# A change to a kernel

A Trainium2 kernel in Tile. Each change is traced through the code before it is run; then its result is given, and at the end why.

## The inputs

From the reference program:

~~~python
kernel_name = 'mk_seq_postln_d2_jaxref_r4_2a3e0e'
~~~

The reference program's inputs, by name, type and shape:

~~~text
L0_attn_x: float32 [8, 512, 256]
L0_attn_Wq: float32 [256, 256]
L0_attn_Wk: float32 [256, 256]
L0_attn_Wv: float32 [256, 256]
L0_attn_Wo: float32 [256, 256]
L0_ffn_w_red: float32 [256, 16]
L0_ffn_wg: float32 [8, 16]
L0_ffn_W1: float32 [8, 256, 512]
L0_ffn_b1: float32 [8, 512]
L0_ffn_W2: float32 [8, 512, 256]
L0_ffn_b2: float32 [8, 256]
L1_attn_qkv_w: float32 [256, 768]
L1_attn_qkv_b: float32 [768]
L1_attn_rq_w: float32 [256, 64]
L1_attn_rq_b: float32 [64]
L1_attn_rkv_w: float32 [256, 128]
L1_attn_rkv_b: float32 [128]
L1_attn_rout_w: float32 [64, 256]
L1_attn_rout_b: float32 [256]
L1_attn_out_w: float32 [256, 256]
L1_attn_out_b: float32 [256]
L1_attn_gl_w: float32 [16, 1]
L1_attn_gr_w: float32 [16, 1]
L1_ffn_ln_g: float32 [256]
L1_ffn_ln_b: float32 [256]
L1_ffn_bn_g: float32 [256]
L1_ffn_bn_b: float32 [256]
L1_ffn_bn_mean: float32 [256]
L1_ffn_bn_var: float32 [256]
L1_ffn_Wr: float32 [256, 8]
L1_ffn_br: float32 [8]
L1_ffn_W_down: float32 [8, 256, 64]
L1_ffn_b_down: float32 [8, 64]
L1_ffn_W_up: float32 [8, 64, 256]
L1_ffn_b_up: float32 [8, 256]
~~~

## The kernel

This version passes the check below. Parts that the changes do not touch are left out, as marked.

~~~python
from contextlib import ExitStack
import numpy as np
import concourse.bass as bass
import concourse.tile as tile
from concourse import mybir
from concourse.masks import make_identity
from concourse._compat import with_exitstack
F32 = mybir.dt.float32
BF16 = mybir.dt.bfloat16
I32 = mybir.dt.int32
AF = mybir.ActivationFunctionType
ALU = mybir.AluOpType
AX = mybir.AxisListType
PSUM = bass.MemoryType.PSUM
P = 128
S = 512
NT = S // P
D = 256
NC = D // P
HD = 16
E = 8
# ... lines 22 to 28 left out
LD = 64
# ... lines 30 to 45 left out
def postln_d2_kernel(ctx: ExitStack, tc: tile.TileContext, a, out):
    nc = tc.nc
    nb = a["x"].shape[0]
    assert nb == B
    const = ctx.enter_context(tc.tile_pool(name="const", bufs=1))
    wts = ctx.enter_context(tc.tile_pool(name="wts", bufs=1))
    tok = ctx.enter_context(tc.tile_pool(name="tok", bufs=3))
    feat = ctx.enter_context(tc.tile_pool(name="feat", bufs=4))
    tmp = ctx.enter_context(tc.tile_pool(name="tmp", bufs=4))
    ppool = ctx.enter_context(tc.tile_pool(name="ppool", bufs=4))
    qkp = ctx.enter_context(tc.tile_pool(name="qkp", bufs=3))
# ... lines 57 to 59 left out
    dram = ctx.enter_context(tc.tile_pool(name="dram", bufs=2, space=bass.MemoryType.DRAM))
    small = ctx.enter_context(tc.tile_pool(name="small", bufs=2))
# ... lines 62 to 71 left out
    def bank_f():
        return ps_f.tile([P, S], F32, tag="f", name="bank_f")
    def load(shape, src, name, pool=wts):
        t = pool.tile(shape, F32, tag=name, name=name)
        nc.sync.dma_start(t, src)
        return t
    def rows(ap):
        return ap.rearrange("(c p) n -> p c n", p=P)
# ... lines 80 to 85 left out
    ident = const.tile([P, P], F32, tag="ident", name="ident")
    make_identity(nc, ident)
    def load_xT(b):
        t = feat.tile([P, NC, S], F32, tag="f", name="xT")
        nc.sync.dma_start(t, rows(a["xT"][b]))
        return t
    xTs = {0: load_xT(0)}
    wqkv0 = wts.tile([P, NC, 3 * D], F32, tag="wqkv", name="wqkv0")
    wq0, wk0, wv0 = (wqkv0[:, :, i * D : (i + 1) * D] for i in range(3))
    nc.scalar.dma_start(wq0, rows(a["wqT"]))
    nc.scalar.dma_start(wk0, rows(a["wkT"]))
    rot = load([P, P], a["c_rot"], "rot")
    def lasting(name):
        return rowp.tile([P, 2 * (D + 1)], F32, tag="row", name=name)
    cos, sin, maskc = (lasting(name)[:, 0:S] for name in ("cos", "sin", "maskc"))
    nc.scalar.dma_start(cos, a["c_cos"])
    nc.sync.dma_start(sin, a["c_sin"])
    pm = load([P, 4], a["c_pm"], "pm")
# ... lines 104 to 110 stand in the diff
    tri = load([P, P], a["c_tri"], "tri")
    iotak = load([P, NSLOT + 1], a["c_iotak"][:, 0 : NSLOT + 1], "iotak")
    tid = load([P, 2, B * NT], a["c_tid"], "tid")
    ce = load([P, E], a["c_ce"], "ce")
    ecell = load([P, 1], a["c_ecell"], "ecell")
    bounds = load([P, 2, NC], a["c_bounds"], "bounds")
    padrow = load([P, NSLOT], a["c_padrow"], "padrow")
    maskw = load([P, 2 * P], a["c_maskw"], "maskw")
    maskw0 = load([P, P], a["c_maskw0"], "maskw0")
    neghalf = const.tile([P, 1], F32, tag="neghalf", name="neghalf")
    nc.gpsimd.memset(neghalf, -0.5)
    vps = []
    for i in range(2):
        vp = const.tile([P, NT, D // HD, 2 * HD], F32, tag=f"vp{i}", name=f"vp{i}")
        nc.gpsimd.memset(vp, 1.0)
        vps.append(vp)
    mxs = []
    for g in range(2):
        mx = const.tile([P, NT, 4, 2 * HD], F32, tag=f"mx{g}", name=f"mx{g}")
# ... lines 130 to 135 left out
    for i in range(2):
        den_d.append(dram.tile([2, 4, S], F32, tag=f"den{i}", name=f"den{i}", bufs=1))
        rec = dram.tile([2, 4, 2, S], F32, tag=f"rec{i}", name=f"rec{i}", bufs=1)
        for par in range(2):
# ... lines 140 to 147 left out
    lists = const.tile([P, NC, P], F32, tag="lists", name="lists")
    nc.gpsimd.memset(lists, 0.0)
    iotab = const.tile([P, P], BF16, tag="iotab", name="iotab")
    places = tmp.tile([P, S], F32, tag="t", name="places")[:, 0:P]
    nc.sync.dma_start(places, a["c_iotak"])
    nc.vector.tensor_copy(iotab, places)
    iotac = const.tile([P, NC * P], BF16, tag="iotac", name="iotac")
# ... lines 155 to 160 left out
    def rsqrt(x, n):
        nc.gpsimd.tensor_tensor(x, x, neghalf.to_broadcast([P, n]), ALU.pow)
    def rsqrt_eps(dst, src, n):
        nc.vector.tensor_scalar(dst, src, EPS, None, ALU.add)
        rsqrt(dst, n)
    waiting = []
# ... lines 167 to 177 stand in the diff
            cost = next(gen)
        except StopIteration:
            queue.remove(gen)
            return
        if cost == SIDE:
# ... lines 183 to 202 stand in the diff
                step(aside[0])
                continue
            awake = [gen for gen in awake if gen not in side]
            if debt[0] <= 0 or not awake:
                break
            turn[0] += 1
            step(awake[len(awake) > 1 and turn[0] % turns[0] == 0])
    def finish(gen, seq, what):
        before = debt[0]
        while what not in seq:
            step(gen)
# ... lines 214 to 219 stand in the diff
            pt = bank_f()
            for t in range(NT):
                nc.tensor.transpose(
# ... lines 223 to 229 stand in the diff
                dst_ps, w[:, kc, col : col + m], xT[:, kc, :],
                start=(kc == 0), stop=(kc == NC - 1),
            )
    class Layernorm:
        def __init__(self, dst, src, eps=None, twice=False):
# ... lines 235 to 238 left out
            self.factor = None
            if twice:
                self.factor = small.tile([P, NT], F32, tag="factor", name="factor", bufs=3)
# ... lines 242 to 260 left out
        def apply(self, lo=0, hi=NT):
            for t in range(lo, hi):
# ... lines 263 to 269 left out
                nc.scalar.activation(
                    self.dst[:, t, :], self.src[:, t, :], AF.Identity,
                    bias=self.nm[:, t : t + 1], scale=self.rs[:, t : t + 1],
                )
            if self.factor is not None:
                rsqrt(self.factor[:, lo:hi], hi - lo)
    def values(vp, w, col, xT):
        for tt in range(NT // 2):
            ps = bank_f()
            for i in range(2):
                t = 2 * tt + i
                for kc in range(NC):
                    nc.tensor.matmul(
                        ps[:, i * D : (i + 1) * D], xT[:, kc, t * P : (t + 1) * P],
                        w[:, kc, col : col + D], start=(kc == 0), stop=(kc == NC - 1),
                    )
            sv = ps.rearrange("p (t g u d) -> p t g u d", t=2, u=2, d=HD)
            dv = vp[:, 2 * tt : 2 * tt + 2].rearrange("p t (g u) d -> p t g u d", u=2)
            for u in range(2):
                dst, src = dv[:, :, :, u, u * HD : (u + 1) * HD], sv[:, :, :, u, :]
# ... lines 290 to 296 stand in the diff
            seq, g, unit = work
            qk, par = seq["qk"][g // 2], g % 2
            pair = u if side == 0 else 1 - u
            mine = [bank_s() if side == 0 else bank_w() for _ in range(2)]
            banks.append(mine)
            at = 0
            for i, t in enumerate(unit):
                x0, nx = lay["keys" if side == 0 else "queries"][t]
                for j in range(2):
                    st = slice(64 * pair + 32 * j, 64 * pair + 32 * j + 32)
                    products.append((
                        i, mine[j][:, at : at + nx], qk[st, side, par, t * P : (t + 1) * P],
# ... lines 309 to 314 stand in the diff
                    nc.tensor.matmul(dst, lhsT, rhs, start=True, stop=True, skip_group_check=True)
        if top is not None:
            seq, g, unit = top
            mx, col = mxs[g % 2], HD * (1 - g % 2)
            mine = banks.pop(0)
            for j in range(2):
                at = 0
                for qt in unit:
                    nk = lay["keys"][qt][1]
                    junk = junkp.tile([P, S], BF16, tag="junk", name="junk")
                    nc.vector.tensor_tensor_reduce(
                        out=junk[:, 0:nk], in0=mine[j][:, at : at + nk], in1=lay["mask"](nk),
# ... lines 327 to 329 left out
                    at += nk
        if low is None:
            return None
        seq, g, unit = low
        mine = banks.pop(0)
        n = sum(lay["queries"][kt][1] for kt in unit)
# ... lines 336 to 338 left out
        for view, pattern, base, ck in lay["select"](unit, pT):
            nc.gpsimd.affine_select(
                view, view, pattern, ALU.is_ge, 0.0, base=base, channel_multiplier=ck
            )
# ... lines 343 to 348 stand in the diff
                mt[:, qt * P : (qt + 1) * P], mxs[par][:, qt].rearrange("p s r -> p (s r)"), ident
            )
        q = seq["qk"][c][:, 0, par, :]
        nc.vector.scalar_tensor_tensor(q, mt, -1.0, q, ALU.mult, ALU.add)
    def weighted(lay, seq, g, unit, pts, av):
        c, par = g // 2, g % 2
# ... lines 355 to 360 stand in the diff
                    seq["values"][:, kt, 8 * c + 2 * s + par, :], pts[s // 2][:, s % 2, at : at + nq],
                    start=(kt == 0), stop=(kt == lay["last"]), skip_group_check=True,
                )
            at += nq
    def normalise(lay, seq, c, ev):
        den, rec = den_d[c], rec_d[c]
        for par in range(2):
            nc.sync.dma_start(den[par], ev[16 * (1 - par) :: 32, par, :])
# ... lines 369 to 371 left out
        def reciprocals():
            rc = evp.tile([P, 2, S], F32, tag="rc", name="rc", bufs=1)
            parts.append(rc)
            nc.vector.tensor_scalar(dn, dn, 1e-30, lay["double"], ALU.max, ALU.mult)
            nc.vector.reciprocal(dn, dn)
            for par in range(2):
                nc.sync.dma_start(
                    rec[par, :, par, :].rearrange("s (h k) -> s h k", k=64),
                    dn[32 * par : 32 * par + 32, :],
                )
                nc.sync.dma_start(
# ... lines 383 to 393 stand in the diff
            if lay["bias"] is None:
                nc.vector.tensor_tensor(o, ev[:, 0, :], ev[:, 1, :], ALU.add)
            else:
                nc.vector.scalar_tensor_tensor(
# ... lines 398 to 407 stand in the diff
            seqs[b] = {"done": 0}
            gen = prepare(b, seqs[b])
            queue.append(gen)
            return gen
        nu = len(lay["k_units"])
# ... lines 413 to 416 left out
        def end(b):
            ending[b] = conclude(b, seqs[b])
            queue.append(ending[b])
        def maxima(i):
# ... lines 421 to 424 left out
            finish(ready[b], seqs[b], g // 2)
            return seqs[b], g, lay["q_units"][k]
        late = []
        def products():
# ... lines 429 to 434 stand in the diff
            nc.scalar.copy(seq["ev"][:, g % 2, :], av)
            if g % 2 == 1:
                normalise(lay, seq, g // 2, seq["ev"])
        def first():
            for i in range(nu + 1):
                for u in range(2):
                    scores(lay, maxima(i), None, u)
                    yield
            take_max(seqs[0], 0)
        def follow():
            for i, (n, k) in enumerate(steps):
                advance(i, n, k)
            products()
            if lay["third"]:
                drain()
            else:
                end(nb - 1)
        def advance(i, n, k):
# ... lines 453 to 455 left out
            if k == 0 and g == 0:
# ... lines 457 to 460 left out
                seq["oT"] = feat.tile([P, NC, S], F32, tag="f", name="oT")
# ... lines 462 to 468 left out
            third = late and lay["third"]
# ... lines 470 to 482 left out
    def project_residual(oT, w, x, pairs=range(NT // 2)):
        for tt in pairs:
            ps = bank_f()
# ... lines 486 to 495 left out
    def first_argmax(dl, oh, n):
# ... lines 497 to 502 left out
        if oh is not None:
            nc.vector.tensor_tensor(oh, io, mn.unsqueeze(2).to_broadcast([P, n, E]), ALU.is_equal)
        return mn
    def indirect(out, out_index, in_, in_index):
        return nc.gpsimd.indirect_dma_start(
            out=out, in_=in_,
            out_offset=out_index if out_index is None else bass.IndirectOffsetOnAxis(ap=out_index, axis=0),
            in_offset=in_index if in_index is None else bass.IndirectOffsetOnAxis(ap=in_index, axis=0),
        )
    seqs0, seqs1 = {}, {}
    lay0 = {
        "last": 2, "third": False, "first": 0.6, "double": 1.0, "bias": None,
        "mask": lambda nk: maskc[:, S - nk :],
        "keys": [(0, (qt + 1) * P) for qt in range(NT)],
        "queries": [(kt * P, S - kt * P) for kt in range(NT)],
        "q_units": [(3,), (2, 0), (1,)], "k_units": [(0,), (1, 3), (2,)],
        "select": lambda unit, pT: [
            (pT[:, :, at : at + P], [[0, 2], [1, P]], 0, -1)
            for at in ((0, S - P) if len(unit) > 1 else (0,))
        ],
# ... lines 523 to 529 stand in the diff
        nc.sync.dma_start(seq["x"], tokens(a["x"][b]))
        seq["qk"] = []
        for c in range(NC):
            if c == 1 and b % 2 == 0:
                qk = w2[:, :, E - 2 : E, :].rearrange("p (a u) e d -> p a u (e d)", a=2)
            else:
                qk = qkp.tile([P, 2, 2, S], F32, tag="qk", name="qk")
            seq["qk"].append(qk)
            for j, (w, scale) in enumerate(((wq0, QSCALE), (wk0, 1.0))):
                ps = bank_f()
                project_T(ps, w, c * P, xT)
                raw = tmp.tile([P, S], F32, tag="t", name="raw")
# ... lines 542 to 548 stand in the diff
                nc.vector.tensor_tensor(rs, rp, sin, ALU.mult)
                yield 0.9
                yield SIDE
                nc.vector.tensor_tensor(rs, rs, rc, ALU.add)
                for par in range(2):
                    if j == 0:
                        nc.gpsimd.tensor_scalar(
                            qk[:, j, par, :], rs, pm[:, par : par + 1], 1.0, ALU.mult, ALU.mult
                        )
                    else:
                        nc.gpsimd.tensor_scalar(
                            qk[:, j, par, :], rs, pm[:, par : par + 1], pm[:, 2 + par : 3 + par],
# ... lines 561 to 564 left out
            if c == 0:
                yield from values(vps[b % 2], wv0, 0, xT)
# ... lines 567 to 573 stand in the diff
        wgn = small.tile([E, 1], F32, tag="wgn", name="wgn")
        nc.vector.tensor_reduce(wgn, wgsq, AX.X, ALU.add)
        half = small.tile([E, 1], F32, tag="half", name="half")
        nc.gpsimd.memset(half, 0.5)
# ... lines 578 to 587 stand in the diff
            if e < E - 2:
                nc.sync.dma_start(w2[:, :, e, :], rows(a["W2"][e]))
        if b == nb - 2:
            for e in range(E - 2, E):
                nc.sync.dma_start(w2[:, :, e, :], rows(a["W2"][e]))
    def layer0_conclude(b, seq):
        x1 = seq["x"]
# ... lines 595 to 620 stand in the diff
        nc.vector.tensor_reduce(mx, lgv, AX.X, ALU.max)
        dl = small.tile([P, NT, E], F32, tag="dl", name="dl", bufs=1)
        nc.vector.tensor_tensor(dl, lgv, mx.unsqueeze(2).to_broadcast([P, NT, E]), ALU.subtract)
        ex = small.tile([P, NT, E], F32, tag="ex", name="ex", bufs=1)
# ... lines 625 to 631 stand in the diff
        nc.vector.reciprocal(seq["rows"][:, :, D], den)
        nc.sync.dma_start(tokens(x1d[b * S : (b + 1) * S, :]), seq["rows"])
        ohf = oh.rearrange("p t e -> p (t e)")
        rk = bank_f()
        for i, w in enumerate((tri, ones)):
            nc.tensor.matmul(
                rk[:, i * NT * E : (i + 1) * NT * E], w, ohf, start=True, stop=True,
                skip_group_check=True,
# ... lines 640 to 648 left out
            base[:, b * NT : (b + 1) * NT, :], ALU.add,
        )
# ... lines 651 to 657 stand in the diff
        col = small.tile([P, NT], F32, tag="col", name="col")
        nc.vector.tensor_copy(col, ki)
# ... lines 660 to 664 left out
        for tt in range(NT // 2):
            yield SIDE
            hot = hotp.tile([P, 2, 4 * P], BF16, tag="hot", name="hot")
            hots.append(hot)
            for i in range(2):
                t = 2 * tt + i
# ... lines 671 to 674 left out
                    )
                nc.vector.tensor_scalar(
# ... lines 677 to 683 stand in the diff
                hot, i = hots[t // 2], t % 2
                for k in range(2):
                    nc.tensor.matmul(
                        lt[:, c * P : (c + 1) * P], hot[:, i, (2 + c) * P : (3 + c) * P],
                        hot[:, i, k * P : (k + 1) * P], start=(t == 0 and k == 0),
                        stop=(t == NT - 1 and k == 1), skip_group_check=True,
# ... lines 690 to 693 left out
        if b + 1 >= nb - 1:
            yield from layer0_listing(b + 1 - (nb - 1))
    listed = {}
    early = const.tile([P, NC], F32, tag="early", name="early")
    chosen = const.tile([P, NC], F32, tag="chosen", name="chosen")
    def layer0_listing(stage):
# ... lines 700 to 702 left out
            both = small.tile([P, E], F32, tag="both", name="both")
# ... lines 704 to 720 left out
        for i in range(2 * NC - 1):
            nc.vector.tensor_tensor(
# ... lines 723 to 729 stand in the diff
        sl = small.tile([P, 2, NC], F32, tag="sl", name="sl")
        nc.vector.scalar_tensor_tensor(
# ... lines 732 to 737 left out
        sel = small.tile([P, NC, n], F32, tag="sel", name="sel", bufs=1)
        for c in range(NC):
# ... lines 740 to 746 stand in the diff
                nc.tensor.matmul(
                    at[0:m, i * P : i * P + n], ecell if i else lists[:, c, :], sel[:, c, :],
                    start=(c == 0), stop=(c == NC - 1), skip_group_check=True,
                )
        gi = const.tile([P, n], I32, tag=f"gi{stage}", name=f"gi{stage}")
        nc.vector.tensor_scalar(gi, at[:, 0:n], -1.0, 0.0, ALU.add, ALU.max)
        no = small.tile([P, n], F32, tag="no", name="no")
        nc.vector.scalar_tensor_tensor(
            no, at[:, 0:n], 0.0, padrow[:, first : first + n], ALU.is_equal, ALU.mult
        )
        si = const.tile([P, n], I32, tag=f"si{stage}", name=f"si{stage}")
        nc.vector.scalar_tensor_tensor(si, at[:, 0:n], -1.0, no, ALU.add, ALU.add)
        ei = const.tile([1, n], I32, tag=f"ei{stage}", name=f"ei{stage}")
        nc.vector.tensor_copy(ei, at[0:1, P : P + n])
        listed[stage] = gi, si, ei
        yield 0.4
    def layer0_slots(w1, w2, beside):
        b2b = qkp.tile([P, 2, 2, S], F32, tag="qk", name="b2b").rearrange("p a b (u d) -> p (a b u) d", d=D)
        nc.sync.dma_start(b2b, a["b2"].unsqueeze(0).to_broadcast([P, E, D]))
# ... lines 766 to 783 left out
        def gathered(j):
            pt = bank_v()
# ... lines 786 to 791 left out
        def hidden(j):
            ps = pss[j] = [bank_s(), bank_w()]
# ... lines 794 to 801 left out
        def activated(j):
            h, g, ps = hgs[j][:, 0, :], hgs[j][:, 1, :], pss[j]
            for hc in range(NHC):
                nc.tensor.transpose(ps[1][:, hc * P : (hc + 1) * P], h[:, hc * P : (hc + 1) * P], ident)
            for hc in range(NHC):
                nc.scalar.activation(
                    g[:, hc * P : (hc + 1) * P], ps[1][:, hc * P : (hc + 1) * P], AF.Gelu,
                    bias=b1c[:, hc, bass.ds(es[j], 1)],
# ... lines 810 to 839 left out
        for j in range(NSLOT + 3):
# ... lines 841 to 844 left out
            if j < NSLOT:
                expert(j)
# ... lines 847 to 853 stand in the diff
                outputs(j - 2)
            other(SHAREB)
# ... lines 856 to 864 left out
    lay1 = {
        "last": NT - 1, "third": True, "first": 1.0, "double": 2.0, "bias": None, "mask": lambda nk: maskw if nk > P else maskw0,
        "keys": [(0, P)] + [((qt - 1) * P, 2 * P) for qt in range(1, NT)],
# ... lines 868 to 871 left out
    def latent(xT, seq):
        pool = rem1.tile([P, NC, 2, NLAT], F32, tag="pool", name="pool", bufs=1)
        nc.vector.tensor_reduce(
            pool[:, :, 0, :], xT.rearrange("p c (l k) -> p c l k", k=S // NLAT), AX.X, ALU.add
        )
        nc.vector.tensor_copy(pool[:, :, 1, :], pool[:, :, 0, :])
# ... lines 878 to 884 stand in the diff
                ps[0:LD, 0:NLAT], rkvw[:, kc, 0:LD], pool[:, kc, 0, :],
                start=(kc == 0), stop=(kc == NC - 1),
            )
        for kc in range(NC):
            nc.tensor.matmul(
                ps[:, P : P + LD], pool[:, kc].rearrange("p u l -> p (u l)"),
                rkvw[:, kc, LD : 2 * LD], start=(kc == 0), stop=(kc == NC - 1),
                skip_group_check=True,
            )
        rk = rem1.tile([LD, NLAT], F32, tag="rk", name="rk", bufs=1)
        nc.scalar.activation(rk, ps[0:LD, 0:NLAT], AF.Identity, bias=rkb, scale=NLAT / S)
        rv = rem1.tile([P, LD], F32, tag="rv", name="rv", bufs=1)
        nc.vector.scalar_tensor_tensor(rv, ps[:, P : P + LD], NLAT / S, rvb, ALU.mult, ALU.add)
        nc.gpsimd.tensor_tensor(
            kbd[0:LD].rearrange("p (h l) -> p h l", l=NLAT), rk.unsqueeze(1).to_broadcast([LD, LH, NLAT]),
            latblk.unsqueeze(2).to_broadcast([LD, LH, NLAT]), ALU.mult,
        )
        rvbd = rem1.tile([P, 2, LD], F32, tag="rvbd", name="rvbd", bufs=1)
# ... lines 903 to 909 stand in the diff
            for i in range(2):
                t = 2 * tt + i
# ... lines 912 to 920 left out
            pl = tmp.tile([P, S], F32, tag="t", name="pl")
            pls.append(pl)
            p8 = pl.rearrange("p (h l) -> p h l", l=NLAT)
            nc.vector.tensor_tensor(
                p8, s8, mx.unsqueeze(2).to_broadcast([P, 2 * LH, NLAT]), ALU.subtract
# ... lines 926 to 928 left out
        for tt, pl in enumerate(pls):
# ... lines 930 to 933 left out
            nc.vector.reciprocal(den, den)
            if tt == 0:
                nc.vector.tensor_scalar(den[:, 0:LH], den[:, 0:LH], rowm[:, 1:2], None, ALU.mult)
# ... lines 937 to 943 stand in the diff
            for t in range(NT):
                nc.tensor.transpose(
                    tp[:, t * P : (t + 1) * P],
# ... lines 947 to 966 stand in the diff
            )
            yield 0.9
        seq["rem"] = rem
    fetched = {}
    def layer1_fetch(b):
        fetched[b] = (tok if b < 2 else tok1).tile(
            [P, NT, D], F32, tag="k" if b < 2 else "k1", name="x2"
        )
        nc.sync.dma_start(fetched[b], tokens(x2d[b * S : (b + 1) * S, :]))
    def layer1_prepare(b, seq):
# ... lines 977 to 983 stand in the diff
        seq["qk"] = []
        for c in range(NC):
            if c == 1 and b % 2 == 1:
                qk = rem1.tile([P, 2, 2, S], F32, tag="qk1", name="qk1", bufs=1)
            else:
                qk = qkp.tile([P, 2, 2, S], F32, tag="qk", name="qk")
            seq["qk"].append(qk)
            for j, scale in enumerate((qsc, pm)):
                ps = bank_f()
                project_T(ps, wqkv, j * D + c * P, xT)
                for par in range(2):
                    nc.scalar.activation(
                        qk[:, j, par, :], ps, AF.Identity,
                        bias=qkb[:, j, c, par : par + 1], scale=scale[:, par : par + 1],
# ... lines 998 to 1000 left out
            if c == 0:
                yield from values(vps[b % 2], wqkv, 2 * D, xT)
                seq["values"] = vps[b % 2]
# ... lines 1004 to 1010 stand in the diff
            nc.gpsimd.tensor_tensor(xv, xv, ob.unsqueeze(1).to_broadcast([P, 2, D]), ALU.add)
        yield from latent(xT, seq)
    def layer1_conclude(b, seq):
# ... lines 1014 to 1020 stand in the diff
            nc.tensor.matmul(z, gr, rem[:, c, :], start=False, stop=True)
            g = tmp.tile([P, S], F32, tag="t", name="g")
# ... lines 1023 to 1039 stand in the diff
                yield from project_residual(oT, wo1, x3, [tt])
# ... lines 1041 to 1047 stand in the diff
            pt = bank_f()
            for t in range(NT):
                nc.tensor.transpose(
                    pt[:, t * P : (t + 1) * P], zn[:, t, c * P : (c + 1) * P], ident
                )
            nc.scalar.activation(
# ... lines 1054 to 1060 stand in the diff
        zb = tmp.tile([P, S], F32, tag="t", name="zb")
        nc.vector.tensor_copy(
# ... lines 1063 to 1069 stand in the diff
                lg[:, 0:E], zb[:, kc * P : (kc + 1) * P], wr[:, kc, :], start=(kc == 0),
                stop=(kc == NC - 1),
# ... lines 1072 to 1078 stand in the diff
        ie = first_argmax(l1.unsqueeze(1), None, 1)
        ei = small.tile([P, 1], I32, tag="ei", name="ei")
        nc.vector.tensor_scalar(ei, ie, float(E), None, ALU.add)
        ex = small.tile([P, E], F32, tag="l1ex", name="l1ex")
# ... lines 1083 to 1090 stand in the diff
        nc.sync.dma_start(
            wd[:, :, 0:FH], a["W_down"][bass.ds(e, 1)].rearrange("e (c p) h -> p (e c) h", p=P)
        )
        nc.sync.dma_start(bd[0:FH, :], a["b_down"][bass.ds(e, 1)].rearrange("e h -> h e"))
# ... lines 1095 to 1101 stand in the diff
        nc.vector.scalar_tensor_tensor(gates[:, 1], factor, EPS, factor, ALU.mult, ALU.mult)
        ps = bank_f()
# ... lines 1104 to 1110 stand in the diff
            for i in range(2):
                t = 2 * tt + i
                nc.tensor.matmul(
                    ps[:, i * D : (i + 1) * D], hT[0 : FH + 1, t * P : (t + 1) * P], wu[0 : FH + 1, :],
                    start=True, stop=True,
                )
            for i in range(2):
                t = 2 * tt + i
                nc.vector.scalar_tensor_tensor(
                    y[:, t, :], ps[:, i * D : (i + 1) * D], gates[:, 0, t : t + 1], y[:, t, :],
                    ALU.mult, ALU.add,
                )
            yield 1.0
            if b == nb - 1:
# ... lines 1125 to 1131 stand in the diff
            for tt in range(NT // 2):
                t = slice(2 * tt, 2 * tt + 2)
                yield from norm.apply(t.start, t.stop)
                nc.sync.dma_start(tokens(out[b])[:, t], y[:, t])
        yield 0.0
# ... lines 1137 to 1141 left out
    qsc = const.tile([P, 2], F32, tag="qsc", name="qsc")
    qkb = const.tile([P, 2, NC, 2], F32, tag="qkb", name="qkb")
# ... lines 1144 to 1158 left out
    with (
        tc.tile_pool(name="experts", bufs=1) as experts, tc.tile_pool(name="hotp", bufs=2) as hotp,
    ):
        w1 = experts.tile([P, E, NC, HID], F32, tag="w1", name="w1")
        w2 = experts.tile([P, NHC, E, D], F32, tag="w2", name="w2")
        with tc.manual_schedule(engines=ORDERED):
# ... lines 1165 to 1170 left out
            wqkv = load([P, NC, 3 * D], rows(a["qkv_w"]), "wqkv")
            bqk = load([P, 2 * NC], column(a["qkv_b"][0 : 2 * D]), "bqk")
            layer0_slots(w1, w2, layer1_begin)
    w1p = ctx.enter_context(tc.tile_pool(name="w1p", bufs=1))
    tok1 = ctx.enter_context(tc.tile_pool(name="tok1", bufs=5))
    zt1 = ctx.enter_context(tc.tile_pool(name="zt1", bufs=2))
    rem1 = ctx.enter_context(tc.tile_pool(name="rem1", bufs=3))
    wo1 = load([P, NC, D], rows(a["out_w"]), "wo")
    def load1(shape, src, name):
        return load(shape, src, name, pool=w1p)
    bv = load1([P, NC], column(a["qkv_b"][2 * D : 3 * D]), "bv")
    rowm = load1([P, 2], a["c_rowm"], "rowm")
    rqw = load1([P, NC, LD], rows(a["rq_w"]), "rqw")
    rqb = load1([LD, 1], a["rq_b"].unsqueeze(1), "rqb")
    rkvw = load1([P, NC, 2 * LD], rows(a["rkv_w"]), "rkvw")
    rkb = load1([LD, 1], a["rkv_b"][0:LD].unsqueeze(1), "rkb")
    rvb = load1([P, LD], spread(a["rkv_b"][LD : 2 * LD], LD), "rvb")
    rq = w1p.tile([P, S], F32, tag="rq", name="rq")
    nc.sync.dma_start(rq[LD:P, :], a["c_block"])
    kbd = w1p.tile([P, LH * NLAT], F32, tag="kbd", name="kbd")
# ... lines 1191 to 1197 stand in the diff
    glr = w1p.tile([P, 2], F32, tag="glr", name="glr")
    for h in range(P // HD):
        nc.sync.dma_start(glr[h * HD : (h + 1) * HD, 0:1], a["gl_w"])
        nc.sync.dma_start(glr[h * HD : (h + 1) * HD, 1:2], a["gr_w"])
    lng = load1([P, NC], column(a["ln_g"]), "lng")
    lnb = load1([P, NC], column(a["ln_b"]), "lnb")
    bng = load1([P, NC], column(a["bn_g"]), "bng")
    bnb = load1([P, NC], column(a["bn_b"]), "bnb")
    bnm = load1([P, NC], column(a["bn_mean"]), "bnm")
    bnv = load1([P, NC], column(a["bn_var"]), "bnv")
    wr = load1([P, NC, E], rows(a["Wr"]), "wr")
    br = load1([P, E], spread(a["br"], E), "br")
    gl = w1p.tile([P, P], F32, tag="gl", name="gl")
    gr = w1p.tile([P, P], F32, tag="gr", name="gr")
    wd = w1p.tile([P, NC, FH + 1], F32, tag="wd", name="wd")
    nc.gpsimd.memset(wd[:, :, FH : FH + 1], 0.0)
    bd = w1p.tile([FH + 1, 1], F32, tag="bd", name="bd")
    nc.gpsimd.memset(bd[FH : FH + 1, :], 1.0)
    bna = w1p.tile([P, NC], F32, tag="bna", name="bna")
    bnc = w1p.tile([P, NC], F32, tag="bnc", name="bnc")
    lay1["bias"] = bv
    def layer1_constants():
# ... lines 1220 to 1227 left out
        nc.vector.tensor_tensor(bnc, bnb, bnc, ALU.subtract)
        nc.vector.tensor_scalar(bna, bna, 1.0 / S, None, ALU.mult)
        opened.append(True)
# ... lines 1231 to 1237 stand in the diff
    f = np.float32
    inv = (1.0 / np.power(f(10000.0), np.arange(0, HD, 2, dtype=f) / f(HD))).astype(f)
    ang = np.arange(S, dtype=f)[:, None] * inv[None, :]
    ang = np.tile(np.repeat(ang, 2, axis=1), (1, P // HD)).T
# ... lines 1242 to 1251 left out
    maskw0 = maskw[:, P:].copy()
    maskw0[0, 0] = 0.0
    odd = p % 32 >= HD
    one = np.stack([(p % 32) // 2 == HD // 2, p % 32 < 2], axis=1).astype(f)
    pm = np.concatenate([np.stack([~odd, odd], axis=1).astype(f), one], axis=1)
    block = np.arange(S)[None, :] // (S // NLAT) == np.arange(P - LD)[:, None]
# ... lines 1258 to 1318 left out
~~~

## The check

Each version is built for the chip and then run in the instruction-level simulator with its race detector on. The run must end, and the outputs must be finite and agree with the reference within bounds. A version can fail by a data race, a semaphore race, a deadlock, NaN or inf, wrong values, a read of memory that it has not written, or a refusal by the build. The simulator fills memory that was never written with NaN and refuses most reads of bytes that still belong to an earlier tile. Tile gives a tile its slot at its first write; tiles of one tag take their slots in the order in which the code first writes them, while other ready work may be reordered; a deadlock over slots is found when the kernel is built.

## Change 1, to the kernel above

~~~diff
--- before.py
+++ after.py
@@ -104,7 +104,9 @@
     nc.sync.dma_start(wv0, rows(a["wvT"]))
     nc.sync.dma_start(maskc, a["c_maskc"])
     wo0 = load([P, NC, D], rows(a["woT"]), "wo")
-    wred = load([P, NC, HD], rows(a["w_red"]), "wred")
+    wred = wts.tile([P, NC, 32], F32, tag="wred", name="wred")
+    nc.gpsimd.memset(wred, 0.0)
+    nc.sync.dma_start(wred[:, :, 0:HD], rows(a["w_red"]))
     wg = load([E, HD], a["wg"], "wg")
     iota8 = load([P, E], a["c_iota8"], "iota8")
     b1c = load([P, NHC, E], a["b1T"], "b1c")
@@ -167,11 +169,13 @@
     queue = []
     rest = {}
     side = set()
-    units = [0]
+    now = [0.0]
     debt = [0.0]
     turn, turns = [0], [2]
-    def later(units, fn):
-        waiting.append([units, fn])
+    def spent(us):
+        now[0] += us
+    def later(us, fn):
+        waiting.append([now[0] + us, fn])
     def step(gen):
         side.discard(gen)
         try:
@@ -183,20 +187,19 @@
             side.add(gen)
             return
         if isinstance(cost, tuple):
-            cost, n = cost
-            rest[gen] = units[0] + n
+            cost, us = cost
+            rest[gen] = now[0] + cost + us
+        spent(cost)
         debt[0] -= cost
     def other(share):
         for w in list(waiting):
-            w[0] -= 1
-            if w[0] <= 0:
+            if w[0] <= now[0]:
                 waiting.remove(w)
                 w[1]()
-        units[0] += 1
         debt[0] = min(debt[0] + share, 2.0 * share)
         beside = True
         while True:
-            awake = [gen for gen in queue if rest.get(gen, 0) <= units[0]]
+            awake = [gen for gen in queue if rest.get(gen, 0.0) <= now[0]]
             aside = [gen for gen in awake if gen in side]
             if beside and aside:
                 beside = False
@@ -214,6 +217,7 @@
         debt[0] = before
     def drain():
         while waiting or queue:
+            spent(2.0)
             other(2.0)
     def to_features(src, dst):
         for c in range(NC):
@@ -223,7 +227,7 @@
                     pt[:, t * P : (t + 1) * P], src[:, t, c * P : (c + 1) * P], ident
                 )
             nc.scalar.copy(dst[:, c, :], pt)
-            yield (0.8, 1) if c == NC - 1 else 0.8
+            yield (0.8, 2.0) if c == NC - 1 else 0.8
     def project_T(dst_ps, w, col, xT, m=P):
         for kc in range(NC):
             nc.tensor.matmul(
@@ -290,7 +294,7 @@
                 nc.scalar.copy(dst, src)
             yield 1.8
     def scores(lay, top, low, u):
-        products, banks = [], []
+        products, banks, columns = [], [], 0
         for side, work in enumerate((top, low)):
             if work is None:
                 continue
@@ -309,6 +313,8 @@
                         qk[st, 1 - side, par, x0 : x0 + nx],
                     ))
                 at += nx
+            columns = max(columns, at)
+        spent(1.06 / S * columns)
         for i in range(2):
             for part, dst, lhsT, rhs in products:
                 if part == i:
@@ -343,6 +349,7 @@
         return pT
     def take_max(seq, g):
         c, par = g // 2, g % 2
+        spent(0.6)
         mt = bank_f()
         for qt in range(NT):
             nc.tensor.transpose(
@@ -355,6 +362,7 @@
         at = 0
         for kt in unit:
             q0, nq = lay["queries"][kt]
+            spent(0.86 / S * nq)
             for s in range(4):
                 nc.tensor.matmul(
                     av[32 * s : 32 * s + 32, q0 : q0 + nq],
@@ -383,11 +391,11 @@
                     rc[:, par, :],
                     rec[par].rearrange("s z q -> (s z) q").unsqueeze(1).to_broadcast([8, 16, S]),
                 )
-            later(3, product)
+            later(6.0, product)
         def product():
             rc = parts[0]
             nc.gpsimd.tensor_tensor(ev[:, 0, :], ev[:, 0, :], rc[:, 0, :], ALU.mult)
-            later(2, total)
+            later(3.0, total)
         def total():
             rc, o = parts[0], seq["oT"][:, c, :]
             nc.vector.tensor_tensor(ev[:, 1, :], ev[:, 1, :], rc[:, 1, :], ALU.mult)
@@ -398,10 +406,51 @@
                     o, ev[:, 0, :], lay["bias"][:, c : c + 1], ev[:, 1, :], ALU.add, ALU.add
                 )
                 nc.vector.memset(o[:, 0:1], 0.0)
-            later(2 if lay["third"] else 1, done)
+            later(2.5, done)
         def done():
             seq["done"] += 1
-        later(3, reciprocals)
+        later(6.5, reciprocals)
+    def normalise_last(lay, seq, g, av):
+        c, par = g // 2, g % 2
+        if par == 0:
+            seq["tok"] = qkp.tile([P, 2, 2, S], F32, tag="qk", name="tok").rearrange(
+                "p a b s -> p (a b s)"
+            )
+        sums = small.tile([P, NT, 4], F32, tag="sums", name="sums")
+        copy = seq["tok"][:, S : 2 * S]
+        o = seq["tok"][:, 0:S].rearrange("p (t s r) -> p t s r", t=NT, s=4)
+        nc.scalar.copy(copy, av)
+        def over():
+            pt = bank_f()
+            spent(0.6)
+            for t in range(NT):
+                nc.tensor.transpose(
+                    pt[:, t * P : (t + 1) * P], copy[:, t * P : (t + 1) * P], ident
+                )
+            pv = pt.rearrange("p (t s r) -> p t s r", t=NT, s=4)
+            nc.vector.tensor_scalar(
+                sums, pv[:, :, :, HD * (1 - par)], 1e-30, lay["double"], ALU.max, ALU.mult
+            )
+            nc.vector.reciprocal(sums, sums)
+            at = slice(HD * par, HD * par + HD)
+            nc.vector.tensor_tensor(
+                o[:, :, :, at], pv[:, :, :, at],
+                sums.unsqueeze(3).to_broadcast([P, NT, 4, HD]), ALU.mult,
+            )
+            if par == 1:
+                later(2.5, back)
+        def back():
+            pt = bank_f()
+            spent(0.6)
+            for t in range(NT):
+                nc.tensor.transpose(
+                    pt[:, t * P : (t + 1) * P], seq["tok"][:, t * P : (t + 1) * P], ident
+                )
+            oT = seq["oT"][:, c, :]
+            nc.scalar.activation(oT, pt, AF.Identity, bias=lay["bias"][:, c : c + 1])
+            nc.gpsimd.memset(oT[:, 0:1], 0.0)
+            seq["done"] += 1
+        later(2.0, over)
     def attention(lay, seqs, prepare, conclude, usual):
         groups = [(b, g) for b in range(nb) for g in range(4)]
         def begin(b):
@@ -429,6 +478,9 @@
             seq, g, unit, pts, av = late.pop()
             weighted(lay, seq, g, unit, pts, av)
             if unit is not lay["k_units"][-1]:
+                return
+            if lay["third"] and seq is seqs.get(nb - 1) and g >= 2:
+                normalise_last(lay, seq, g, av)
                 return
             if g % 2 == 0:
                 seq["ev"] = evp.tile([P, 2, S], F32, tag="ev", name="ev")
@@ -523,7 +575,7 @@
     }
     def layer0_prepare(b, seq):
         while b not in xTs:
-            yield 0.0, 1
+            yield 0.0, 0.5
         xT = xTs.pop(b)
         seq["rows"] = tok.tile([P, NT, D + 1], F32, tag="k", name="x_sb")
         seq["x"] = seq["rows"][:, :, 0:D]
@@ -542,7 +594,7 @@
                 nc.scalar.activation(raw, ps, AF.Copy, scale=scale)
                 rc = tmp.tile([P, S], F32, tag="t", name="rcos")
                 nc.gpsimd.tensor_tensor(rc, raw, cos, ALU.mult)
-                yield 1.8, 1
+                yield 1.8, 2.0
                 rp = bank_f()
                 nc.tensor.matmul(rp, rot, raw, start=True, stop=True)
                 rs = tmp.tile([P, S], F32, tag="t", name="rsin")
@@ -567,7 +619,7 @@
                 seq["values"] = vps[b % 2]
         if b + 1 < nb:
             xTs[b + 1] = load_xT(b + 1)
-    wgT = const.tile([HD, E], F32, tag="wgT", name="wgT")
+    wgT = const.tile([P, E], F32, tag="wgT", name="wgT")
     def router_rows():
         wgsq = small.tile([E, HD], F32, tag="wgsq", name="wgsq")
         nc.vector.tensor_tensor(wgsq, wg, wg, ALU.mult)
@@ -578,10 +630,13 @@
         nc.gpsimd.tensor_tensor(wgn, wgn, half, ALU.pow)
         nc.vector.tensor_scalar(wgn, wgn, 1e-4, None, ALU.max)
         nc.vector.reciprocal(wgn, wgn)
-        nc.vector.tensor_scalar(wgsq, wg, wgn, None, ALU.mult)
+        wide = tmp.tile([P, S], F32, tag="t", name="wide")[0:E, 0:P]
+        nc.vector.memset(wide, 0.0)
+        for t in range(NT):
+            nc.vector.tensor_scalar(wide[:, 32 * t : 32 * t + HD], wg, wgn, None, ALU.mult)
         wgps = bank_f()
-        nc.tensor.transpose(wgps[0:HD, 0:E], wgsq, ident[0:E, 0:E])
-        nc.vector.tensor_copy(wgT, wgps[0:HD, 0:E])
+        nc.tensor.transpose(wgps[:, 0:E], wide, ident[0:E, 0:E])
+        nc.vector.tensor_copy(wgT, wgps[:, 0:E])
     def load_experts(b):
         for e in range(2 * b, min(2 * b + 2, E)):
             nc.sync.dma_start(w1[:, e], rows(a["W1"][e]))
@@ -595,26 +650,32 @@
         if b == 0:
             router_rows()
         while seq["done"] < NC:
-            yield 0.0, 1
+            yield 0.0, 0.5
         yield from project_residual(seq["oT"], wo0, x1)
         norm = Layernorm(x1, x1)
         yield from norm.statistics()
-        yield 0.0, 2
+        yield 0.0, 4.5
         yield from norm.apply()
-        yield 0.0, 2
+        yield 0.0, 3.0
         load_experts(b)
         xT = feat.tile([P, NC, S], F32, tag="f", name="x1T")
         yield from to_features(x1, xT)
         xr = bank_f()
-        project_T(xr[0:HD, :], wred, 0, xT, HD)
+        for kc in range(NC):
+            for t in range(NT):
+                nc.tensor.matmul(
+                    xr[32 * t : 32 * t + 32, 0:P], wred[:, kc, :], xT[:, kc, t * P : (t + 1) * P],
+                    start=(kc == 0), stop=(kc == NC - 1), skip_group_check=True,
+                )
         xr_sb = tmp.tile([P, S], F32, tag="t", name="xr_sb")
-        nc.scalar.copy(xr_sb[0:HD, :], xr[0:HD, :])
-        yield 1.8, 1
+        nc.scalar.copy(xr_sb[:, 0:P], xr[:, 0:P])
+        yield 0.9, 2.0
         lg = bank_f()
         for t in range(NT):
+            g = slice(32 * t, 32 * t + HD)
             nc.tensor.matmul(
-                lg[:, t * E : (t + 1) * E], xr_sb[0:HD, t * P : (t + 1) * P], wgT,
-                start=True, stop=True,
+                lg[:, t * E : (t + 1) * E], xr_sb[g, 0:P], wgT[g, :], start=True, stop=True,
+                skip_group_check=True,
             )
         lgv = lg[:, 0 : NT * E].rearrange("p (t e) -> p t e", e=E)
         mx = small.tile([P, NT], F32, tag="lmx", name="lmx")
@@ -625,7 +686,7 @@
         nc.scalar.activation(ex, dl, AF.Exp)
         oh = small.tile([P, NT, E], F32, tag="oh", name="oh")
         expert_of = first_argmax(dl, oh, NT)
-        yield 0.8, 1
+        yield 0.8, 3.0
         yield SIDE
         den = small.tile([P, NT], F32, tag="rden", name="rden")
         nc.vector.tensor_reduce(den, ex, AX.X, ALU.add)
@@ -651,7 +712,7 @@
         nc.vector.tensor_tensor(rank, rank, oh, ALU.mult)
         place = small.tile([P, NT], F32, tag="place", name="place")
         nc.vector.tensor_reduce(place, rank, AX.X, ALU.add)
-        yield 0.6, 1
+        yield 0.6
         ki = small.tile([P, NT], I32, tag="ki", name="ki")
         nc.vector.tensor_copy(ki, place)
         nc.vector.tensor_scalar(ki, ki, P - 1, None, ALU.bitwise_and)
@@ -677,7 +738,7 @@
                     hot[:, i, 2 * P : (2 + n) * P], iotac[:, 0 : n * P], cell[:, t : t + 1], None,
                     ALU.is_equal,
                 )
-        yield 0.0, 1
+        yield 0.0, 3.0
         lt = bank_f()
         for c in range(n):
             for t in range(NT):
@@ -723,7 +784,7 @@
                 mf[:, 2 * NC + i + 1 : 2 * NC + i + 2], mf[:, 2 * NC + i : 2 * NC + i + 1],
                 mf[:, i : i + 1], ALU.add,
             )
-        yield 0.1, 1
+        yield 0.1, 3.0
         r = bank_f()
         nc.tensor.matmul(r[:, 0 : 2 * NC], tri, mf[:, 0 : 2 * NC], start=True, stop=False)
         nc.tensor.matmul(r[:, 0 : 2 * NC], ones, mf[:, 2 * NC :], start=False, stop=True)
@@ -740,7 +801,7 @@
             nc.vector.tensor_scalar(
                 sel[:, c, :], iotak[:, 1 : n + 1], slot[:, c : c + 1], None, ALU.is_equal
             )
-        yield 0.3, 1
+        yield 0.3, 3.0
         at = bank_f()
         for i, m in ((0, P), (1, 1)):
             for c in range(NC):
@@ -847,7 +908,9 @@
                 hidden(j)
             if j + 1 < NSLOT:
                 gathered(j + 1)
+            spent(2.0)
             other(SHAREB)
+            spent(2.0)
             if 0 <= j - 1 < NSLOT:
                 activated(j - 1)
             if 0 <= j - 2 < NSLOT:
@@ -878,7 +941,7 @@
         ps = bank_f()
         project_T(ps[0:LD, :], rqw, 0, xT, LD)
         nc.scalar.activation(rq[0:LD, :], ps[0:LD, :], AF.Identity, bias=rqb, scale=QSCALE)
-        yield 1.8, 1
+        yield 1.8, 2.0
         ps = bank_f()
         for kc in range(NC):
             nc.tensor.matmul(
@@ -903,7 +966,7 @@
         nc.gpsimd.tensor_tensor(
             rvbd, rv.unsqueeze(1).to_broadcast([P, 2, LD]), rvblk, ALU.mult
         )
-        yield 1.0, 2
+        yield 1.0, 4.0
         pls = []
         for tt in range(NT // 2):
             sc = bank_f()
@@ -937,7 +1000,7 @@
             nc.gpsimd.tensor_tensor(
                 p8, p8, den.unsqueeze(2).to_broadcast([P, 2 * LH, NLAT]), ALU.mult
             )
-            yield (0.0, 2) if tt == 1 else 0.0
+            yield (0.0, 5.0) if tt == 1 else 0.0
         plT = rem1.tile([P, 2, S], F32, tag="plT", name="plT", bufs=1)
         for i in range(2):
             tp = bank_f()
@@ -947,20 +1010,21 @@
                     pls[t // 2][:, (t % 2) * D + i * P : (t % 2) * D + (i + 1) * P], ident,
                 )
             nc.scalar.copy(plT[:, i, :], tp)
-            yield (0.8, 1) if i == 1 else 0.8
+            yield (0.8, 2.0) if i == 1 else 0.8
         ps = bank_f()
         for i in range(2):
             nc.tensor.matmul(
-                ps[0:LD, :], rvbd[:, i, :], plT[:, i, :], start=(i == 0), stop=(i == 1)
+                ps[i * LD : (i + 1) * LD, :], rvbd[:, i, :], plT[:, i, :], start=True, stop=True,
+                skip_group_check=True,
             )
         lat = tmp.tile([P, S], F32, tag="t", name="lat")
-        nc.scalar.copy(lat[0:LD, :], ps[0:LD, :])
-        yield 1.8, 1
+        nc.scalar.copy(lat, ps)
+        yield 0.9, 2.0
         rem = rem1.tile([P, NC, S], F32, tag="rem", name="rem")
         for c in range(NC):
             ps = bank_f()
             nc.tensor.matmul(
-                ps, routw[:, c * P : (c + 1) * P], lat[0:LD, :], start=True, stop=True
+                ps, routw[:, c * P : (c + 1) * P], lat, start=True, stop=True
             )
             nc.scalar.activation(
                 rem[:, c, :], ps, AF.Identity, bias=routb[:, c : c + 1], scale=0.5
@@ -977,7 +1041,7 @@
         if b == 0:
             layer1_fetch(0)
             layer1_fetch(1)
-            yield 0.0, 5
+            yield 0.0, 9.0
         seq["x"] = x2 = fetched.pop(b)
         xT = feat.tile([P, NC, S], F32, tag="f", name="x2T")
         yield from to_features(x2, xT)
@@ -1004,7 +1068,7 @@
         if 0 < b < nb - 1:
             layer1_fetch(b + 1)
         while not opened or b > 0 and "rem" not in seqs1[b - 1]:
-            yield 0.0, 1
+            yield 0.0, 0.5
         for tt in range(NT // 2):
             yield SIDE
             xv = x2[:, 2 * tt : 2 * tt + 2, :]
@@ -1014,7 +1078,7 @@
         oT, x3 = seq["oT"], seq["x"]
         for c in range(NC):
             while seq["done"] <= c or "rem" not in seq:
-                yield 0.0, 1
+                yield 0.0, 0.5
             rem = seq["rem"]
             z = bank_f()
             nc.tensor.matmul(z, gl, oT[:, c, :], start=True, stop=False)
@@ -1023,17 +1087,17 @@
             nc.scalar.activation(g, z, AF.Tanh)
             d = tmp.tile([P, S], F32, tag="t", name="d")
             nc.gpsimd.tensor_tensor(d, oT[:, c, :], rem[:, c, :], ALU.subtract)
-            yield 1.8, 2
+            yield 1.8, 3.5
             yield SIDE
             nc.vector.scalar_tensor_tensor(g, g, 1.0, d, ALU.add, ALU.mult)
             nc.vector.scalar_tensor_tensor(oT[:, c, :], rem[:, c, :], 2.0, g, ALU.mult, ALU.add)
-            yield (0.0, 2) if c == NC - 1 else 0.0
+            yield (0.0, 3.0) if c == NC - 1 else 0.0
         zn = tok.tile([P, NT, D], F32, tag="k", name="zn")
         norm = Layernorm(zn, x3, twice=True)
         if b < nb - 1:
             yield from project_residual(oT, wo1, x3)
             yield from norm.statistics()
-            yield 0.0, 3
+            yield 0.0, 5.0
             yield from norm.apply()
         else:
             for tt in range(NT // 2):
@@ -1041,7 +1105,7 @@
                 yield from norm.statistics(2 * tt, 2 * tt + 2)
             for tt in range(NT // 2):
                 yield from norm.apply(2 * tt, 2 * tt + 2)
-        yield 0.0, 2
+        yield 0.0, 3.5
         zT = zt1.tile([P, NC, S], F32, tag="z", name="zT")
         zs = small.tile([P, NC], F32, tag="zs", name="zs")
         for c in range(NC):
@@ -1054,7 +1118,7 @@
                 zT[:, c, :], pt, AF.Identity, bias=lnb[:, c : c + 1], scale=lng[:, c : c + 1],
                 accum_out=zs[:, c : c + 1],
             )
-            yield (0.8, 1) if c == NC - 1 else 0.8
+            yield (0.8, 2.0) if c == NC - 1 else 0.8
         yield SIDE
         nc.vector.tensor_tensor(zs, zs, bna, ALU.mult)
         nc.vector.tensor_tensor(zs, zs, bnc, ALU.add)
@@ -1063,7 +1127,7 @@
             zb[:, 0 : NC * P].rearrange("p (c k) -> p c k", c=NC),
             zs.unsqueeze(2).to_broadcast([P, NC, P]),
         )
-        yield 0.0, 2
+        yield 0.0, 2.5
         lg = bank_f()
         for kc in range(NC):
             nc.tensor.matmul(
@@ -1072,7 +1136,7 @@
             )
         l1 = small.tile([P, E], F32, tag="l1", name="l1")
         nc.vector.tensor_tensor(l1, lg[:, 0:E], br, ALU.add)
-        yield 0.4, 1
+        yield 0.4, 1.5
         mx = small.tile([P, 1], F32, tag="l1mx", name="l1mx")
         nc.vector.tensor_reduce(mx, l1, AX.X, ALU.max)
         nc.vector.tensor_scalar(l1, l1, mx, None, ALU.subtract)
@@ -1083,8 +1147,7 @@
         gate = small.tile([P, 1], F32, tag="gate", name="gate")
         nc.scalar.activation(ex, l1, AF.Exp, accum_out=gate)
         nc.vector.reciprocal(gate, gate)
-        yield 0.1
-        yield 0.0, 2
+        yield 0.1, 2.5
         e = nc.values_load(
             ei[0:1, 0:1], engines=[mybir.EngineType.SP], min_val=0, max_val=E - 1
         )
@@ -1095,7 +1158,7 @@
         wu = rem1.tile([FH + 1, D], F32, tag="wu", name="wu", bufs=1)
         nc.sync.dma_start(wu[0:FH, :], a["W_up"][bass.ds(e, 1)].rearrange("e h d -> (e h) d"))
         nc.sync.dma_start(wu[FH : FH + 1, :], a["b_up"][bass.ds(e, 1)])
-        later(3, lambda: queue.append(layer1_expert(b, norm.factor, zn, zT, wu, gate)))
+        later(5.0, lambda: queue.append(layer1_expert(b, norm.factor, zn, zT, wu, gate)))
     def layer1_expert(b, factor, y, zT, wu, gate):
         gates = small.tile([P, 2, NT], F32, tag="gates", name="gates")
         nc.vector.tensor_scalar(gates[:, 0], factor, gate, None, ALU.mult)
@@ -1104,7 +1167,7 @@
         project_T(ps[0 : FH + 1, :], wd, 0, zT, FH + 1)
         hT = tmp.tile([P, S], F32, tag="t", name="hT")
         nc.scalar.activation(hT[0 : FH + 1, :], ps[0 : FH + 1, :], AF.Relu, bias=bd)
-        yield 1.8, 1
+        yield 1.8, 2.0
         norm = Layernorm(y, y, gates[:, 1])
         for tt in range(NT // 2):
             ps = bank_f()
@@ -1125,7 +1188,7 @@
                 yield from norm.statistics(2 * tt, 2 * tt + 2)
         if b < nb - 1:
             yield from norm.statistics()
-            yield 0.0, 3
+            yield 0.0, 5.0
             yield from norm.apply()
             nc.sync.dma_start(tokens(out[b]), y)
         else:
@@ -1191,7 +1254,9 @@
     nc.sync.dma_start(kbd[LD:P, :], a["c_maskl"])
     latblk = load1([LD, LH], a["c_latblk"], "latblk")
     rvblk = load1([P, 2, LD], a["c_rvblk"], "rvblk")
-    routw = load1([LD, D], a["rout_w"], "routw")
+    routw = w1p.tile([2 * LD, D], F32, tag="routw", name="routw")
+    for i in range(2):
+        nc.sync.dma_start(routw[i * LD : (i + 1) * LD, :], a["rout_w"])
     routb = load1([P, NC], column(a["rout_b"]), "routb")
     hblk = load1([P, P], a["c_hblk"], "hblk")
     ob = load1([P, D], spread(a["out_b"], D), "ob")
@@ -1231,7 +1296,7 @@
     with tc.manual_schedule(engines=ORDERED):
         for _ in begun[0]:
             pass
-        later(3, layer1_constants)
+        later(5.0, layer1_constants)
         follow1()
         drain()
 def _constants():
~~~

### Trace

1. The hunks in order:
 - `wred` widens to `[P, NC, 32]`: gpsimd memset, then a DMA into columns 0:16.
 - The scheduler counts microseconds in `now` instead of `units`; `later`, `step`, `other` and `drain` follow.
 - `scores`, `take_max` and `weighted` call `spent`.
 - `normalise` gets new delays.
 - `normalise_last` is new: tag `qk` tile `tok`, tag `sums`, two `bank_f` tiles.
 - `attention` dispatches to it for layer 1, last sequence, `g >= 2`.
 - `wgT` becomes `[P, E]`, built from `wide` (tag `t`) and one transpose.
 - In `layer0_conclude`, `xr` is written in four 32-partition blocks. `lg` is written by four matmuls that read `xr_sb[g, 0:P]` and `wgT[g, :]`.
 - `latent` writes two 64-partition halves of `ps`, copies all of them to `lat`, and uses a doubled `routw` `[2*LD, D]`.
 - The remaining hunks change yield delays only.

2. `wred`: does anything read unwritten columns? The memset covers all 2*32 columns. The DMA then covers `[:, :, 0:16]`, and the overlap is a tracked write after write. Columns 16:32 are zero. Closed by `nc.gpsimd.memset(wred, 0.0)`.

3. The clock: can a generator sleep for ever? `yield 0.0, 0.5` sets `rest[gen] = now + 0.5`. With no one else awake, `other` breaks at `if debt[0] <= 0 or not awake`. `now` then advances through `spent` in `scores` and `weighted`, through the two `spent(2.0)` calls around `other(SHAREB)`, or through `spent(2.0)` in `drain`. For example, `later(5.0, layer1_constants)` at now = T becomes due once the printed calls have brought the clock to T+5. `SIDE` returns before the tuple test, and a plain cost reaches `spent(cost)` as a number. Progress closes this.

4. Do shorter or longer delays change data? They move the trace position of instructions. `product`, `total` and `done` are still chained one from another, and `done` still gates readers through `seq["done"]`. A trace-order hazard of this kind is in the new function, step 5.

5. `normalise_last`, g=2 (c=1, par=0): `seq["tok"]` is a `[P, 2048]` view. `nc.scalar.copy(copy, av)` writes columns 512:1024. `over` transposes `copy` four times into one bank, all with K=128. The denominators sit at residue `HD * (1 - par)` = 16 of each 32, the same place that `normalise` reads with `ev[16 * (1 - par) :: 32, ...]`. `sums` is `[P, NT, 4]`, and each DVE op has at most one PSUM input. `o` gets residues 0:16.
 For g=3 (par=1) the denominators are at residue 0 and `o` gets residues 16:32, so all 512 columns of `tok` are written before `back` transposes them.
 Could g=3's copy be traced before g=2's `over`? That `over` is due 2 us after g=2's copy. Group 3's `weighted` calls alone spend 0.86/512 times its query columns, and its `scores` calls add more. How often `other` runs in between stands in left-out lines. Nothing printed makes the overlap likely.
 `done` rises once for c=1, in `back`; the bias activation and the memset of column 0 match `total`. Values close.

6. Slot for `tok`: tag `qk` has `bufs=3`. For the last sequence at most two `qk` tiles are its own, and no later layer-1 prepare takes one. Earlier sequences' tiles have readers already traced. No cycle shows.

7. `wgT`: `wide` is `[8, 128]`, memset to zero, then columns `32t:32t+16` get the scaled `wg` for t=0..3. The transpose through `ident[0:E, 0:E]` gives `[128, 8]`, copied whole. Rows 32t..32t+15 hold the needed 16 by 8 block, and the rest are zero. Written before `conclude` reads it, since `router_rows()` comes first for b=0.

8. `xr`: for kc=0 the four matmuls write partitions 0:32, 32:64, 64:96 and 96:128 with `start=True`; for kc=1 the same with `start=False`. The Trainium skill's PSUM page says `first_mm` clears bits per bank and 32-partition quadrant, so t=1's start leaves t=0's bits set. The contraction is 128 rows each, so only the column tile differs, and different column tiles may share a bank on disjoint partitions. `xr[:, 0:P]` is fully written before the copy. Sums are right.

9. `lg`: what row and column tiles do its four matmuls use?
 `g = slice(32 * t, 32 * t + HD)`
 `lg[:, t * E : (t + 1) * E], xr_sb[g, 0:P], wgT[g, :], start=True, stop=True`
 - t=0: operand partitions 0:16, row tile 0, output partitions 0:128, columns 0:8.
 - t=1: partitions 32:48, row tile 32, output 0:128, columns 8:16.
 - t=2: partitions 64:80, row tile 64, columns 16:24.
 - t=3: partitions 96:112, row tile 96, columns 24:32.
 Both operands start at the same legal row position, and the values are right: token p of tile t sits in column p of block t. The `first_mm` clears hurt nothing, since no group accumulates.
 The writes are the question. All four go to one `bank_f` tile, `[P, S]` fp32, which is one 2 KiB bank, and each covers all four quadrants. Before the change every t read `xr_sb[0:HD, ...]`, a single row tile, so no two could run side by side.

10. Does anything separate them? They are adjacent PE instructions with disjoint output columns and no instruction between them. The Trainium skill's page on PSUM says different row tiles may not access the same PSUM bank at the same time, that software must synchronise them, and that two TensorE writes from different row tiles of one tiling mode into one bank and quadrant raise the collision error, measured at 4 or more fp32 columns. Here each writes 8. The TensorE page gives starts about 4 ns apart for matmuls on distinct row groups, so they overlap. Program order on PE gives start and end order only, not exclusion. Tile orders two TensorE instructions by queue alone, which does not cover row tiles. Disjoint columns do not help, since the conflict is by bank and quadrant.

11. Does the existing code ever do this? In `scores`, row slices `64 * pair + 32 * j` differ with j, but the output is `mine[j]`, a separate bank per j. The two sides use `bank_s` and `bank_w`. Each bank there sees one row tile, unlike `lg`. The suspicion of step 9 stands: four row tiles in one bank.

12. `latent`: `ps[0:64]` and `ps[64:128]` come from K=128 matmuls with M=64, so they are different column tiles on disjoint quadrants; `start=True` on both is safe. `lat` is written whole. The second product contracts 128 rows against `routw` loaded twice, which gives (A+B) times W, the former sum. Both halves of `routw` are written by the two DMAs. Closed.

13. Weighing: values, slots, clock and initialisation all close on the printed lines. The fault is the `lg` loop, run first in `layer0_conclude(0)`: adjacent matmuls from row tiles 0, 32, 64 and 96 write one PSUM bank over the same partitions with nothing between them. It repeats for every sequence of layer 0 and comes before any layer 1 change runs. The forecast is a PSUM bank conflict between PE writes, reported as a race.

Verdict before the run: it fails with a data race (chance of passing: 8 in 100).

### Result

The version failed with a data race.

~~~text
PsumBankConflict: PSUM bank conflict (core 0): PE WRITE(bank_f_1940) and the earlier PE WRITE(bank_f_1940) both use PSUM bank 6, partitions 0-31, and nothing orders them: the earlier instruction is PE instruction #586 and engine PE is only synchronized with PE instructions through #578. PSUM collision: two Tensor Engine matmuls from different row tiles (stationary operands at SBUF partitions 0 and 32, tiling mode 32x128) write the same PSUM bank quadrant (partitions 0-127 and 0-127) without ordering. The PE array runs different row tiles of one tiling mode concurrently; on trn2 this is NRT error 1004 (PSUM_COLLISION) at 4 or more fp32 columns per matmul and silently wrong sums at 1-2 columns.
Prior Instruction I-1941 :  PE Matmult out=[dt.float32@bank_f_1940_set:[[512, 128], [1, 8]]] in=[dt.float32@wgT_189_set:[[8, 16], [1, 8]], dt.float32@xr_sb_1855_set:[[512, 16], [1, 128]]] start_tensor_calc=True stop_tensor_calc=True tile_size=(32, 128) tile_position=(0, 0) 
Current Instruction I-1942 :  PE Matmult out=[dt.float32@bank_f_1940_set+8:[[512, 128], [1, 8]]] in=[dt.float32@wgT_189_set+256:[[8, 16], [1, 8]], dt.float32@xr_sb_1855_set+16384:[[512, 16], [1, 128]]] start_tensor_calc=True stop_tensor_calc=True tile_size=(32, 128) tile_position=(32, 0) 
~~~

## Trying a fix

Steps 9 and 10 found this fault. I-1941 and I-1942 are the t=0 and t=1 matmuls of the `lg` loop, from row tiles 0 and 32 (`tile_position=(0, 0)` and `(32, 0)`), each writing 8 columns of `bank_f_1940` in PSUM bank 6 across partitions 0-127.

~~~diff
--- before.py
+++ after.py
@@ -620,5 +620,5 @@
         if b + 1 < nb:
             xTs[b + 1] = load_xT(b + 1)
-    wgT = const.tile([P, E], F32, tag="wgT", name="wgT")
+    wgT = const.tile([P, NT * E], F32, tag="wgT", name="wgT")
     def router_rows():
         wgsq = small.tile([E, HD], F32, tag="wgsq", name="wgsq")
@@ -637,5 +637,8 @@
         wgps = bank_f()
         nc.tensor.transpose(wgps[:, 0:E], wide, ident[0:E, 0:E])
-        nc.vector.tensor_copy(wgT, wgps[:, 0:E])
+        nc.vector.memset(wgT, 0.0)
+        for t in range(NT):
+            g = slice(32 * t, 32 * t + 32)
+            nc.vector.tensor_copy(wgT[g, t * E : (t + 1) * E], wgps[g, 0:E])
     def load_experts(b):
         for e in range(2 * b, min(2 * b + 2, E)):
@@ -672,10 +675,5 @@
         yield 0.9, 2.0
         lg = bank_f()
-        for t in range(NT):
-            g = slice(32 * t, 32 * t + HD)
-            nc.tensor.matmul(
-                lg[:, t * E : (t + 1) * E], xr_sb[g, 0:P], wgT[g, :], start=True, stop=True,
-                skip_group_check=True,
-            )
+        nc.tensor.matmul(lg[:, 0 : NT * E], xr_sb[:, 0:P], wgT, start=True, stop=True)
         lgv = lg[:, 0 : NT * E].rearrange("p (t e) -> p t e", e=E)
         mx = small.tile([P, NT], F32, tag="lmx", name="lmx")
~~~

One matmul contracts all 128 rows of `xr_sb` against a block-diagonal `wgT`, so block t of `lg` takes only rows 32t to 32t+31 and no second row tile exists. Rows 16 to 31 of each block are written, as zeros from `wred`. The new risk is space: `wgT` grows by 96 bytes per partition, and the total rests on left-out lines. A fault in `normalise_last` or in the new delays could also have been hidden; neither looks likely. Chance of passing: 80 in 100.

The patched version passed the check.

The patched version passed, though it was not run on a chip. The patch cures the fault: one matmul from one row tile replaces four, and no wait is added. The padded width of `wred` and `wide` stays; the four 16-row contractions of the `lg` product, which could overlap, are given up. The space total held. The run covers the three hunks together.

## Why change 1 failed

The rule that decides is in the Trainium skill's PSUM page: matmuls from different row tiles of one tiling mode must not write one bank × quadrant at the same time, and software has to order them. The earlier kernel was protected because it read `xr_sb[0:HD, ...]` for every t, which is one row tile.

A chip would be harmed: the skill reports error 1004 at four or more fp32 columns per matmul. This kernel was not run on a chip.

The trace in hindsight. The forecast was right. One sentence of step 1 is false: "The remaining hunks change yield delays only" passes over the two `spent(2.0)` calls that the change adds in `layer0_slots`, which step 3 does count, and the new `later` delays before `layer1_constants` and `layer1_expert`. The fault does not turn on it. Steps 9 and 10 decided it, and step 11 rightly set the loop against `scores`, where `mine[j]` gives each row tile its own bank. Two steps rest on left-out lines: step 5 judges whether group 3's copy can be traced before group 2's `over`, where "Nothing printed makes the overlap likely" is a guess, and step 6 judges the `qk` slots. The failing version was not run past the conflict. The patched version keeps `normalise_last`, the new delays and the doubled `routw` as they were, and it was built without a deadlock and gave right values, so both judgements held in this check.

To carry over. When a change spreads matmuls over different row tiles of one tiling mode, check that no two of those tiles write the same PSUM bank and quadrant without an order between the writes; disjoint columns of the bank are not enough.
